# A change to a kernel

A Trainium2 kernel in raw Bass. Each change is traced through the code before it is run; then its result is given, and at the end why.

## The inputs

From the reference program:

~~~python
kernel_name = 'mk_macaron_d2_jaxref_r4_6ea76e'
~~~

The reference program's inputs, by name, type and shape:

~~~text
L0_attn_x: float32 [8, 1024, 256]
L0_attn_w_qkv: float32 [256, 768]
L0_attn_w_out: float32 [256, 256]
L0_attn_b_out: float32 [256]
L0_ffn_Wr: float32 [256, 8]
L0_ffn_br: float32 [8]
L0_ffn_W_up: float32 [4, 256, 682]
L0_ffn_b_up: float32 [4, 682]
L0_ffn_W_down: float32 [8, 682, 256]
L0_ffn_b_down: float32 [8, 256]
L1_attn_ln_gamma: float32 [256]
L1_attn_ln_beta: float32 [256]
L1_attn_in_proj_w: float32 [1024, 256]
L1_attn_conv_w: float32 [512, 1, 4]
L1_attn_conv_b: float32 [512]
L1_attn_x_proj_w: float32 [96, 512]
L1_attn_dt_proj_w: float32 [512, 64]
L1_attn_dt_proj_b: float32 [512]
L1_attn_A_log: float32 [512, 16]
L1_attn_D: float32 [512]
L1_attn_out_proj_w: float32 [256, 512]
L1_ffn_W_r: float32 [256, 256]
L1_ffn_W_k: float32 [256, 256]
L1_ffn_W_v: float32 [256, 256]
L1_ffn_mu_r: float32 [256]
L1_ffn_mu_k: float32 [256]
~~~

## The kernel

This version passes the check below. Parts that the changes do not touch are left out, as marked.

~~~python
import concourse.bass as bass
from concourse import mybir
from contextlib import ExitStack
fp32 = mybir.dt.float32
bf16 = mybir.dt.bfloat16
i32 = mybir.dt.int32
ACT = mybir.ActivationFunctionType
ALU = mybir.AluOpType
AX = mybir.AxisListType
P = 128
B, L, D = 8, 1024, 256
N_TOK = B * L
LT = L // P
DH = D // P
TILES = N_TOK // P
BANK = 512
EPS = 1e-5
E, GS, F = 8, 2, 682
CAP = N_TOK // E
NG = E // GS
FT = 6
FR = F - (FT - 1) * P
ROW = D + E
def hold(eng, sem, value, passed):
    eng.wait_ge(sem, value)
    eng.sem_inc(passed, 1)
class Link:
    def __init__(self, eng, sem):
        self.eng, self.sem, self.base, self.n = eng, sem, 0, 0
# ... lines 30 to 40 left out
class Pool_:
# ... lines 42 to 48 left out
    def sb(self, name, shape, dt=fp32):
        return self.ctx.enter_context(self.nc.sbuf_tensor(f"{self.stage}_{name}", shape, dt))
    def ps(self, name, shape, dt=fp32):
        return self.ctx.enter_context(self.nc.psum_tensor(f"{self.stage}_{name}", shape, dt))
    def sem(self, name):
        self.all_sems.append(self.nc.alloc_semaphore(f"{self.stage}_{name}"))
        return self.all_sems[-1]
    def sems(self, name, n=2):
        return [self.sem(f"{name}{u}") for u in range(n)]
# ... lines 58 to 64 left out
        ins = dve.bn_aggr(mv[:, t, :], stats[:, t, :])
# ... lines 66 to 71 left out
        ins = dve.tensor_scalar(xn[:, t, :], x[:, t, :], mv[:, t, 0:1], rstd[:, t:t + 1],
                                ALU.subtract, ALU.mult)
# ... lines 74 to 82 left out
def moe(nc, tag, x_in, x_out, xn_dram, st_dram, Wr, br, Wup, bup, Wdown, bdown, consts, front=None):
# ... lines 84 to 90 left out
def moe_router(nc, tag, x_in, x_out, xn_dram, Wr, br, consts, logit, front):
    with ExitStack() as ctx:
        a = Pool_(nc, ctx, tag)
        NX, NO, NN, NPS = 5, 4, 3, 8
        ident = a.sb("ident", [P, P])
# ... lines 96 to 106 left out
        ident_loaded, wr_loaded, fills_ready = a.sem("ident_loaded"), a.sem("wr_loaded"), a.sem("fills_ready")
# ... lines 108 to 111 left out
        if front:
# ... lines 113 to 117 left out
            xb_ready, o_ready, y_ready = a.sem("xb_ready"), a.sem("o_ready"), a.sem("y_ready")
        USES = [(b, "o", k) for b in range(2) for k in range(4)] if front else []
        for b_ in range(B):
# ... lines 121 to 124 left out
        def bank(b, kind, k):
            return ps[order_of[(b, kind, k)] % NPS]
        with nc.Block() as block:
# ... lines 128 to 260 left out
            def _(dve):
                def summed(b):
                    dve.wait_ge(xb_ready, b + 1)
                    for k in range(4):
                        dve.wait_ge(o_ready, 4 * b + k + 1)
                        y = xt[b % NX][:, 2 * k:2 * k + 2, :].rearrange("p t d -> p (t d)")
                        dve.tensor_tensor(y, y, bank(b, "o", k)[:, :], ALU.add).then_inc(y_ready, 1)
# ... lines 268 to 314 left out
def moe_choose(nc, tag, xn_dram, st_dram, consts, logit, slots):
    with ExitStack() as ctx:
        a = Pool_(nc, ctx, tag)
        ident = a.sb("ident", [P, P])
# ... lines 319 to 345 left out
        lo = a.sb("lo", [P, 512], bf16)
# ... lines 347 to 355 left out
        consts_loaded = a.sem("consts_loaded")
# ... lines 357 to 360 left out
        pos_ready, posT_ready = a.sem("pos_ready"), a.sem("posT_ready")
# ... lines 362 to 364 left out
        with nc.Block() as block:
# ... lines 366 to 419 left out
            def _(dve):
# ... lines 421 to 485 left out
                for u in range(2):
                    r, v = slice(NH_ * u, NH_ * (u + 1)), slice(8 * u, 8 * (u + 1))
                    link.inc(dve.scalar_tensor_tensor(slots[r, :, :], psO[r, :, v, 1], float(P), idf[r, :, :],
# ... lines 489 to 494 stand in the diff
    with ExitStack() as ctx:
        a = Pool_(nc, ctx, tag)
        ident = a.sb("ident", [P, P])
# ... lines 498 to 503 stand in the diff
        gate = a.sb("gate", [P, NT, HT])
        y = [a.sb(f"y{u}", [P, HT, D]) for u in range(2)]
        psT = [a.ps(f"psT{k}", [P, BANK]) for k in range(2)]
        psU = [a.ps(f"psU{k}", [P, BANK]) for k in range(4)]
        psD = [a.ps(f"psD{k}", [P, BANK]) for k in range(2)]
        ident_loaded, bu_loaded, ones_ready = a.sem("ident_loaded"), a.sem("bu_loaded"), a.sem("ones_ready")
        wup_loaded, wdn_loaded = a.sems("wup_loaded", NG), a.sems("wdn_loaded", E)
        g_loaded = a.sems("g_loaded", AHEAD)
        psT_ready, gT_ready = a.sem("psT_ready"), a.sem("gT_ready")
# ... lines 513 to 530 stand in the diff
                for u in range(2):
                    pool.memset(mid[u][:, FT - 1, :], 1.0).then_inc(ones_ready, 1)
                def gather(n):
# ... lines 534 to 537 left out
                    for j in range(HT):
                        k = HT * (n % 2) + j
                        pool.indirect_dma_start(
                            out=g[u][:, j, :], out_offset=None, in_=xn_dram,
                            in_offset=bass.IndirectOffsetOnAxis(ap=slots[:, e, k:k + 1], axis=0)).then_inc(g_loaded[u], 16)
                def add(n):
# ... lines 544 to 548 left out
                    for j in range(HT):
                        k = HT * u + j
                        pool.indirect_dma_start(
                            out=x_out, out_offset=bass.IndirectOffsetOnAxis(ap=slots[:, e, k:k + 1], axis=0),
                            in_=y[u][:, j, :], in_offset=None, compute_op=ALU.add).then_inc(y_added[u], 16)
                for n in range(AHEAD):
                    gather(n)
                for n in range(NT):
                    add(n)
                    if n + AHEAD < NT:
                        gather(n + AHEAD)
                for v in range(2):
                    pool.wait_ge(y_added[v], 16 * HT * E)
# ... lines 562 to 577 stand in the diff
                    u = n % 2
                    for h in range(DH):
                        dve.wait_ge(psT_ready, DH * n + h + 1)
                        dve.tensor_copy(gT[u][:, h, :], psT[h][:, :]).then_inc(gT_ready, 1)
                    dve.tensor_scalar(gate[:, n, :], g[n % AHEAD][:, :, D + n // 2], 0.5, None, ALU.mult).then_inc(gate_ready, 1)
# ... lines 583 to 601 left out
            def _(pe):
                def turn(n):
                    u = n % AHEAD
                    pe.wait_ge(g_loaded[u], 16 * HT * (n // AHEAD + 1))
                    for h in range(DH):
                        if n:
                            pe.wait_ge(gT_ready, DH * (n - 1) + h + 1)
                        for j in range(HT):
                            ins = pe.transpose(psT[h][:, j * P:(j + 1) * P], g[u][:, j, h * P:(h + 1) * P], ident[:, :])
                        ins.then_inc(psT_ready, 1)
                def up(n):
# ... lines 613 to 639 stand in the diff
                for n in range(NT):
                    up(n)
# ... lines 642 to 654 left out
def qkv(nc, tag, x_in, qs, ks, vs, Wqkv, consts):
    with ExitStack() as ctx:
        a = Pool_(nc, ctx, tag)
        ident = a.sb("ident", [P, P])
# ... lines 659 to 675 left out
        consts_loaded, fills_ready = a.sem("consts_loaded"), a.sem("fills_ready")
# ... lines 677 to 683 left out
        with nc.Block() as block:
# ... lines 685 to 712 left out
            def _(act):
                def turned(b, k):
# ... lines 715 to 850 left out
def attention(nc, tag, qs, ks, vs, oT, rdd, consts):
    with ExitStack() as ctx:
# ... lines 853 to 870 left out
        on = [a.sb(f"on{u}", [P, L]) for u in range(2)]
# ... lines 872 to 875 left out
        consts_loaded, ones_ready = a.sem("consts_loaded"), a.sem("ones_ready")
# ... lines 877 to 903 left out
        AHEAD = 1.3
# ... lines 905 to 1143 left out
def channel_mix(nc, tag, x_in, x_out, WrT, WkT, WvT, mu, consts):
    with ExitStack() as ctx:
        a = Pool_(nc, ctx, tag)
        ident = a.sb("ident", [P, P])
# ... lines 1148 to 1151 left out
        NX, NPS = 5, 8
# ... lines 1153 to 1159 left out
        before = a.sb("before", [P, 2, DH, L])
# ... lines 1161 to 1165 left out
        xo = [a.sb(f"xo{u}", [P, LT // 2, BANK]) for u in range(2)]
# ... lines 1167 to 1176 left out
        USES = [(b, "t", k) for b in range(2) for k in range(4)]
        for b_ in range(B):
# ... lines 1179 to 1181 left out
        def bank(b, kind, k):
            return ps[order_of[(b, kind, k)] % NPS]
        with nc.Block() as block:
# ... lines 1185 to 1221 left out
            def _(act):
# ... lines 1223 to 1227 left out
                def turned(b):
# ... lines 1229 to 1375 left out
DI, NS, TAPS, DTR = 512, 16, 4, 64
IT_ = DI // P
XR = DTR + 2 * NS
EPS2 = 1e-6
DG = 32
NB = P // DG
NQ = NS // NB
UPB = IT_ * NQ * NB
def mamba_inputs(nc, tag, x_in, x_res, dd, dud, bcd, ucd, zsd, w, consts):
    with ExitStack() as ctx:
        a = Pool_(nc, ctx, tag)
        ident = a.sb("ident", [P, P])
# ... lines 1388 to 1397 left out
        NX, NCV, NPS, NDU = 3, 3, 4, 3
# ... lines 1399 to 1410 left out
        uc = [a.sb(f"uc{u}", [P, IT_, L]) for u in range(2)]
        xd = a.sb("xd", [XR, L])
        dl = [[a.sb(f"dl{u}_{j}", [P, L]) for j in range(IT_)] for u in range(2)]
        pos = [a.sb(f"pos{j}", [P, L]) for j in range(IT_)]
        du = [a.sb(f"du{u}", [P, L]) for u in range(NDU)]
        ps = [a.ps(f"ps{k}", [P, L]) for k in range(NPS)]
        consts_loaded, fills_ready = a.sem("consts_loaded"), a.sem("fills_ready")
        x_loaded, xr_stored = a.sems("x_loaded", NX), a.sem("xr_stored")
# ... lines 1419 to 1423 left out
        c0_ready, c_step, cv_ready, uc_ready = (a.sem(n) for n in ("c0_ready", "c_step", "cv_ready", "uc_ready"))
# ... lines 1425 to 1430 stand in the diff
        for b_ in range(B):
            USES += [(b_, k, j) for k, j in (("u", 1), ("z", 0), ("u", 2), ("z", 1), ("u", 3), ("z", 2), ("z", 3))]
            if b_ + 1 < B:
                USES += [(b_ + 1, "t", 0), (b_ + 1, "t", 1)]
            USES += [(b_, "xp", 0)]
            if b_ + 1 < B:
                USES += [(b_ + 1, "u", 0)]
            USES += [(b_, "dt", j) for j in range(IT_)]
# ... lines 1439 to 1444 stand in the diff
                def load(b):
                    sp.dma_start(xt[b % NX][:, :, :], rows(x_in, b)).then_inc(x_loaded[b % NX], 16)
                def residual(b):
                    sp.wait_ge(xr_ready, b + 1)
# ... lines 1449 to 1455 stand in the diff
                for dst, src in ((ident[:, :], consts["ident"]), (vec[:, :], w["vec"]),
                                 (w_in[:, :, :], w["w_in"].rearrange("(h p) e -> p h e", p=P))):
                    sp.dma_start(dst, src).then_inc(consts_loaded, 16)
                load(1)
                for dst, src in ((w_x[:, :, :], w["w_x"].rearrange("(h p) e -> p h e", p=P)), (w_dt[:, :], w["w_dt"])):
                    sp.dma_start(dst, src).then_inc(consts_loaded, 16)
# ... lines 1462 to 1494 left out
            def _(pool):
                pool.memset(neg_half[:, :], -0.5).then_inc(fills_ready, 1)
                pool.wait_ge(fills_ready, 1)
                def scales(b):
# ... lines 1499 to 1509 left out
                    pool.tensor_tensor(vr[:, :], v, r1[:, :], ALU.mult).then_inc(p_step, 1)
                    pool.tensor_scalar(one_r[b % 2][:, :], r1[:, :], 1.0, None, ALU.add).then_inc(scales_ready, 1)
                    pool.wait_ge(p_step, n + 3)
                    pool.tensor_tensor(vrr[:, :], vr[:, :], r1[:, :], ALU.mult).then_inc(p_step, 1)
                    pool.tensor_tensor(mr[b % 2][:, :], m, r1[:, :], ALU.mult).then_inc(scales_ready, 1)
                    pool.wait_ge(p_step, n + 4)
                    pool.tensor_scalar(veps2[:, :], vrr[:, :], EPS2, None, ALU.add).then_inc(p_step, 1)
                    pool.wait_ge(p_step, n + 5)
# ... lines 1518 to 1542 stand in the diff
                    if b >= 2 and h == 0:
                        act.wait_ge(z_ready, IT_ * (b - 1))
                    act.wait_ge(t_ready, DH * b + h + 1)
                    act.activation(hT[b % 2][:, h, :], ps[place(b, "t", h)][:, :], ACT.Identity,
                                   scale=gamma(h), bias=beta(h)).then_inc(hT_ready, 1)
                def tap_last(b, j):
# ... lines 1549 to 1552 left out
                    act.activation(cv[n % NCV][:, :], ps[place(b, "u", j)][:, :], ACT.Identity,
# ... lines 1554 to 1621 left out
            def _(dve):
# ... lines 1623 to 1682 left out
                for b in range(B):
# ... lines 1684 to 1694 left out
                    if b + 3 < B:
# ... lines 1696 to 1701 stand in the diff
                    b, kind, j = use
                    if kind == "u":
                        pe.wait_ge(cv_ready, IT_ * b + j + 1)
                    elif kind == "z":
                        pe.wait_ge(zs_ready, IT_ * b + j + 1)
                    elif kind == "t":
                        pe.wait_ge(hT_ready, DH * b + j + 1)
                    elif kind == "xp":
                        pe.wait_ge(xd_ready, b + 1)
                    else:
                        pe.wait_ge(pos_ready, IT_ * b + j + 1)
# ... lines 1713 to 1752 left out
def mamba_scan(nc, tag, dd, dud, bcd, yd, w_alog, consts):
# ... lines 1754 to 1758 left out
    with ExitStack() as ctx:
        a = Pool_(nc, ctx, tag)
        gsum = a.sb("gsum", [P, DG])
        ident = a.sb("ident", [P, P])
# ... lines 1763 to 1766 left out
        dlt = [a.sb(f"dlt{v}", [P, NB, L]) for v in range(2)]
        duT = [a.sb(f"duT{v}", [P, NC, P]) for v in range(2)]
        du = a.sb("du", [P, L])
        dA = [a.sb(f"dA{k}", [P, L]) for k in range(2)]
        hs = [a.sb(f"hs{k}", [P, L]) for k in range(2)]
        hc = [a.sb(f"hc{k}", [P, L]) for k in range(2 * NB)]
# ... lines 1773 to 1779 stand in the diff
        diag_ready, diag_begun = a.sem("diag_ready"), a.sem("diag_begun")
        dA_ready, dB_ready, scanned, weighed = a.sem("dA_ready"), a.sem("dB_ready"), a.sem("scanned"), a.sem("weighed")
        summed, ys_ready, ys_stored, passed = a.sem("summed"), a.sem("ys_ready"), a.sem("ys_stored"), a.sem("passed")
        SCANNED0, WEIGHED0, SUMMED0, YS0 = 4, 10, 2, 1
        BEFORE = 1
        def place(n, u):
            return n + NS if u and n < TWICE else n
        def due(n, c):
            if n < TWICE:
                return T_B + 2 + (n * NC + c) * 40 // (TWICE * NC)
            if n < 2 * NB:
# ... lines 1791 to 1794 left out
        TURN_AT = {T_B: 0, **{SU * j + T_U: j + 1 for j in range(IT_)}}
        TURNS = len(TURN_AT)
        def turn_count(t, last):
            return 2 + t - (1 if last else 0)
        def order(last):
            out = []
            for k in range(UPB):
                out.append(("unit", k))
                if k in TURN_AT and not (last and TURN_AT[k] in (0, IT_)):
                    out.append(("turn", TURN_AT[k]))
            return out
        def sequences(eng, step):
            with eng.Fori(0, B // 2 - 1) as i:
# ... lines 1808 to 1811 left out
        with nc.Block() as block:
            @block.sync
# ... lines 1814 to 1819 stand in the diff
                    sp.dma_start(dlt[j % 2][DG * k:DG * (k + 1), :, :],
                                 dd[b][j * P:(j + 1) * P, :].rearrange("(r d) t -> d r t", d=DG)).then_inc(dlt_loaded[j % 2], 16)
                def weights(b, g):
                    for k in range(NB):
                        n = NS + NB * g + k
                        sp.dma_start(ct[DG * k:DG * (k + 1), g, :],
                                     bcd[b][n:n + 1, :].to_broadcast([DG, L])).then_inc(ct_loaded[g], 16)
                def inputs(b, j, count):
                    hold(sp, turned, count, passed)
                    sp.dma_start(du[:, :], dud[b][j * P:(j + 1) * P, :]).then_inc(du_loaded, 16)
# ... lines 1830 to 1852 stand in the diff
            @block.scalar
            def _(act):
                act.wait_ge(consts_loaded, 48)
                act.activation(aneg[:, :], aneg[:, :], ACT.Exp).then_inc(a_step, 1)
                act.wait_ge(a_step, 1)
                act.mul(aneg[:, :], aneg[:, :], -1.0).then_inc(a_step, 1)
                act.sem_inc(ys_ready, YS0)
                act.sem_inc(ys_stored, 16)
                act.wait_ge(a_step, 2)
                def block_(n, c, u):
                    ins = act.activation(diag[:, place(n, u), c, :], ident[:, :], ACT.Copy, scale=bt[u][:, c, n:n + 1])
# ... lines 1864 to 1908 left out
                act.wait_ge(diag_begun, sum(n >= NB for n, c in MADE_FIRST))
                act.sem_inc(diag_ready, sum(n >= NB and c == NC - 1 for n, c in MADE_FIRST))
# ... lines 1911 to 1914 left out
            def _(pe):
                pe.wait_ge(consts_loaded, 48)
                pe.sem_inc(summed, SUMMED0)
                def turn_b(s, loads):
                    hold(pe, du_loaded, 16 * loads, passed)
# ... lines 1920 to 1929 stand in the diff
                    for c in range(NC):
                        for m in range(NB):
                            ins = pe.matmul(psB[s][DG * m:DG * (m + 1), c * P:(c + 1) * P],
                                            duT[j % 2][:, c, DG * r:DG * (r + 1)],
                                            diag[:, place(NB * g + m, u), c, :], start=True, stop=True)
                    ins.then_inc(dB_ready, 1)
                def sums(b, G):
                    g = G % NQ
                    pe.wait_ge(weighed, WEIGHED0 + UPB * b + NB * (G + 1))
                    if g == 0:
                        pe.wait_ge(ys_ready, YS0 + IT_ * b + G // NQ + 1)
                    for c in range(0, L, BANK):
                        for r in range(NB):
                            ins = pe.matmul(psY[DG * r:DG * (r + 1), c:c + BANK], gsum[:, :],
                                            hc[NB * (g % 2) + r][:, c:c + BANK], start=(g == 0), stop=(g == NQ - 1))
                    ins.then_inc(summed, 1)
                def step(b, u, last):
                    uses = order(last)
                    before = order(False)
                    for i, (kind, x) in enumerate(uses):
# ... lines 1950 to 1953 left out
                            pe.wait_ge(scanned, SCANNED0 + UPB * b - UPB * back + y + 1)
# ... lines 1955 to 1961 stand in the diff
                            pe.wait_ge(turn_copied, TURNS * b + (turn_count(j, last) + 1 if j else 2))
                        if j == 0 and q % NB == 0:
                            pe.wait_ge(diag_ready, NS * b + NB * (q // NB + 1))
                        unit(x, s, u, j)
                        G = (x - LAG_ - NB + 1) // NB
# ... lines 1967 to 1973 stand in the diff
                        pe.matmul(psY[DG * r:DG * (r + 1), c:c + BANK], gsum[:, :], hc[r][:, c:c + BANK], start=True, stop=False)
                sequences(pe, step)
                sums(B - 1, UPB // NB - 1)
            @block.vector
            def _(dve):
                dve.sem_inc(scanned, SCANNED0)
                dve.wait_ge(turn_copied, 1)
                dve.wait_ge(consts_loaded, 48)
                for n, c in MADE_FIRST:
                    if n >= NB:
                        dve.tensor_scalar(diag[:, n, c, :], ident[:, :], bt[0][:, c, n:n + 1], None, ALU.mult).then_inc(diag_begun, 1)
# ... lines 1985 to 2009 left out
def mamba_mix(nc, tag, x_res, yd, ucd, zsd, w_outT, d_vec, x_out, WrT, WkT, WvT, mu, consts):
    with ExitStack() as ctx:
        a = Pool_(nc, ctx, tag)
        ident = a.sb("ident", [P, P])
# ... lines 2014 to 2019 left out
        NX, NPS = 4, 8
        g = [a.sb(f"g{u}", [P, IT_, L]) for u in range(2)]
        uc = [a.sb(f"uc{j}", [P, L]) for j in range(IT_)]
# ... lines 2023 to 2030 left out
        before = a.sb("before", [P, 2, DH, L])
# ... lines 2032 to 2035 left out
        y = a.sb("y", [P, LT // 2, BANK])
        xo = [a.sb(f"xo{u}", [P, LT // 2, BANK]) for u in range(2)]
        ps = [a.ps(f"ps{k}", [P, BANK]) for k in range(NPS)]
        w_loaded, mu_loaded, ident_loaded, mix_w_loaded = (a.sem(n) for n in ("w_loaded", "mu_loaded", "ident_loaded", "mix_w_loaded"))
        dv_loaded, omu_ready, fills_ready = a.sem("dv_loaded"), a.sem("omu_ready"), a.sem("fills_ready")
        g_loaded, zs_loaded = a.sems("g_loaded", IT_), a.sems("zs_loaded", IT_)
        x_loaded, xo_stored = a.sems("x_loaded", NX), a.sems("xo_stored")
        skip_ready, gated, o_ready, sum_ready = (a.sem(n) for n in ("skip_ready", "gated", "o_ready", "sum_ready"))
        bn_ready, stats_ready, veps_ready, rstd_ready = (a.sem(n) for n in ("bn_ready", "stats_ready", "veps_ready", "rstd_ready"))
        xn_ready, t_ready, xT_ready = a.sem("xn_ready"), a.sem("t_ready"), a.sem("xT_ready")
        before_ready, mix_ready = a.sem("before_ready"), a.sem("mix_ready")
# ... lines 2047 to 2059 stand in the diff
        with nc.Block() as block:
            @block.sync
            def _(sp):
                def load(b):
# ... lines 2064 to 2076 stand in the diff
                for b in range(3):
                    load(b)
                for b in range(B):
# ... lines 2080 to 2082 left out
                    sp.dma_start(rows(x_out, b), xo[b % 2][:, :, :].rearrange("p c (j d) -> p (c j) d", d=D)).then_inc(xo_stored[b % 2], 16)
                for u in range(2):
                    sp.wait_ge(xo_stored[u], 16 * (B // 2))
            @block.gpsimd
# ... lines 2087 to 2093 stand in the diff
                        pool.wait_ge(skip_ready, IT_ * b + j + 1)
                        pool.tensor_tensor(g[b % 2][:, j, :], g[b % 2][:, j, :], zs[j][:, :], ALU.mult).then_inc(gated, 1)
                def rstds(b):
                    pool.wait_ge(stats_ready, b + 1)
                    pool.tensor_scalar(veps[:, :], mv[:, :, 1], EPS, None, ALU.add).then_inc(veps_ready, 1)
# ... lines 2099 to 2105 left out
                for b in range(B):
# ... lines 2107 to 2112 left out
                    for c in range(4):
                        pool.wait_ge(y_ready, 4 * b + c + 1)
                        pool.tensor_tensor(xo[b % 2][:, c, :], y[:, c, :],
                                           xt[b % NX][:, 2 * c:2 * c + 2, :].rearrange("p t d -> p (t d)"),
                                           ALU.add).then_inc(xo_ready, 1)
            @block.scalar
            def _(act):
                act.dma_start(dv[:, :], d_vec).then_inc(dv_loaded, 16)
                act.dma_start(w[:, :, :], w_outT.rearrange("(h p) e -> p h e", p=P)).then_inc(w_loaded, 16)
                act.dma_start(ident[:, :], consts["ident"]).then_inc(ident_loaded, 16)
# ... lines 2123 to 2129 stand in the diff
                        act.wait_ge(mix_ready, 4 * b)
                    for k in range(2 * DH):
                        h, q = k // 2, k % 2
                        act.wait_ge(t_ready, 4 * b + k + 1)
                        act.copy(xT[:, h, 1 + q * BANK:1 + (q + 1) * BANK], bank(b, "t", k)[:, :]).then_inc(xT_ready, 1)
# ... lines 2135 to 2147 left out
                for b in range(B):
# ... lines 2149 to 2156 left out
                    for c in range(4):
# ... lines 2158 to 2160 left out
                        act.activation(sg[:, c, :], bank(b, "r", c)[:, :], ACT.Sigmoid).then_inc(sg_ready, 1)
                    if b + 1 < B:
                        turned(b + 1)
                        shifted(b + 1)
            @block.vector
            def _(dve):
                dve.wait_ge(mu_loaded, 16)
                dve.tensor_scalar(omu[:, :, :], mus[:, :, :], -1.0, 1.0, ALU.mult, ALU.add).then_inc(omu_ready, 1)
                dve.wait_ge(dv_loaded, 16)
                def skips(b):
                    for j in range(IT_):
                        dve.wait_ge(g_loaded[j], 32 * (b + 1))
                        dve.scalar_tensor_tensor(g[b % 2][:, j, :], uc[j][:, :], dv[:, j:j + 1], g[b % 2][:, j, :],
                                                 ALU.mult, ALU.add).then_inc(skip_ready, 1)
                def summed(b, k):
                    if k == 0:
                        dve.wait_ge(x_loaded[b % NX], 16 * (b // NX + 1))
                        if b:
                            dve.wait_ge(stats_ready, b)
                    dve.wait_ge(o_ready, 4 * b + k + 1)
                    x = xt[b % NX][:, 2 * k:2 * k + 2, :].rearrange("p t d -> p (t d)")
                    dve.tensor_tensor(x, x, bank(b, "o", k)[:, :], ALU.add).then_inc(sum_ready, 1)
                    dve.wait_ge(sum_ready, 4 * b + k + 1)
                    for t in (2 * k, 2 * k + 1):
                        dve.bn_stats(stats[:, t, :], xt[b % NX][:, t, :]).then_inc(bn_ready, 1)
# ... lines 2186 to 2193 left out
                def normed(b):
# ... lines 2195 to 2198 left out
                    for t in range(LT):
                        dve.tensor_scalar(xn[:, t, :], xt[b % NX][:, t, :], mv[:, t, 0:1],
                                          rstd[:, t:t + 1], ALU.subtract, ALU.mult).then_inc(xn_ready, 1)
                def mixed(b, k):
# ... lines 2203 to 2206 left out
                    dve.scalar_tensor_tensor(mix[:, m, h, :], xT[:, h, 1:1 + L], mus[:, m, h:h + 1],
                                             before[:, m, h, :], ALU.mult, ALU.add).then_inc(mix_ready, 1)
                skips(0)
                for k in range(4):
# ... lines 2211 to 2227 stand in the diff
                        dve.wait_ge(sg_ready, 4 * b + c + 1)
                        dve.wait_ge(v_ready, 4 * b + c + 1)
                        dve.scalar_tensor_tensor(y[:, c, :], bank(b, "v", c)[:, :], 0.5, sg[:, c, :],
                                                 ALU.mult, ALU.mult).then_inc(y_ready, 1)
                        if b + 1 < B:
                            mixed(b + 1, c)
                        if b + 2 < B:
                            summed(b + 2, c)
# ... lines 2236 to 2238 left out
            def _(pe):
# ... lines 2240 to 2262 left out
                def by_row(dst, src, wt, c, ready):
                    for j in range(2):
                        t = 2 * c + j
                        for h in range(DH):
                            ins = pe.matmul(dst[:, j * D:(j + 1) * D], src[:, h, t * P:(t + 1) * P],
# ... lines 2268 to 2274 stand in the diff
                    if kind == "o":
                        outputs(dst, b, k)
                    elif kind == "t":
# ... lines 2278 to 2280 left out
                    elif kind == "k":
# ... lines 2282 to 2306 left out
def laid_out(inputs):
# ... lines 2308 to 2313 left out
    bu = np.zeros((NG, FT * P), np.float32)
# ... lines 2315 to 2333 left out
def build(nc, x, out, w, c):
# ... lines 2335 to 2344 left out
    dd, dud, ucd, zsd = (dram(n, [B, DI, L]) for n in ("dd", "dud", "ucd", "zsd"))
    yd = dram("yd", [1 + B, DI, L])
# ... lines 2347 to 2364 left out
        return nc.dram_tensor(name, a.shape, mybir.dt.from_np(a.dtype), kind="ExternalInput").ap()
# ... lines 2366 to 2371 left out
~~~

## The check

Each version is built for the chip and then run in the instruction-level simulator with its race detector on. The run must end, and the outputs must be finite and agree with the reference within bounds. A version can fail by a data race, a semaphore race, a deadlock, NaN or inf, wrong values, a read of memory that it has not written, or a refusal by the build. The simulator fills memory that was never written with NaN and refuses most reads of bytes that still belong to an earlier tile. The race detector takes semaphore waits and drains, with what follows from them, as order. Queue order serves between TensorE's matmuls and transposes, except in the row-tile case below; on another engine it does not order a compute instruction's write after an earlier compute instruction's read, whatever the distance. It also counts as data races, when nothing orders them, two engines on one PSUM bank and 32-partition quadrant, reads included; two matmuls from different row tiles of one tiling mode into one bank and quadrant; and two Pool instructions in which different Q7 cores both read or both write the same 16 partitions, the cores being counted from each operand's start partition. A wait on an engine's compute instruction covers its earlier compute instructions. Most reads of SBUF or PSUM bytes last written under another tensor's name are refused, padding included.

## Change 1, to the kernel above

~~~diff
--- before.py
+++ after.py
@@ -489,6 +489,7 @@
                                                       ALU.mult, ALU.add))
                 link.wait()
 def moe_ffn(nc, tag, x_out, xn_dram, Wup, bup, Wdown, bdown, consts, slots):
+    HI = 64
     HALF, HT = 512, 4
     NT = 2 * E
     AHEAD = 4
@@ -498,6 +499,8 @@
         wup = a.sb("wup", [P, NG, DH, F])
         bu = a.sb("bu", [P, NG, FT])
         wdn = a.sb("wdn", [P, E, FT, D])
+        wdn_hi = a.sb("wdn_hi", [P, E, D])
+        bu_hi = a.sb("bu_hi", [P, NG * FT])
         g = [a.sb(f"g{u}", [P, HT, ROW]) for u in range(AHEAD)]
         gT = [a.sb(f"gT{u}", [P, DH, HALF]) for u in range(2)]
         mid = [a.sb(f"mid{u}", [P, FT, HALF]) for u in range(2)]
@@ -513,18 +516,30 @@
         up_ready, mid_ready = a.sem("up_ready"), a.sem("mid_ready")
         down_ready, y_ready, gate_ready = a.sem("down_ready"), a.sem("y_ready"), a.sem("gate_ready")
         y_added = a.sems("y_added")
+        def up_count(n, f):
+            e, u = n // 2, n % 2
+            return 2 * FT * e + (2 * (FT - 1) + u if f == FT - 1 else (FT - 1) * u + f) + 1
+        def place(n, f):
+            e, u = n // 2, n % 2
+            return ((2 * FT - 1) * e + (2 * (FT - 1) if f == FT - 1 else (FT - 1) * u + f)) % 4
+        def freed(n, f):
+            e, m = n // 2, (2 * (FT - 1) if f == FT - 1 else (FT - 1) * (n % 2) + f) - 4
+            return 2 * FT * e + m + 1 if m >= 0 else 2 * FT * (e - 1) + m + 2 * FT - 1 + (2 if m == -1 else 1)
         with nc.Block() as block:
             @block.sync
             def _(sp):
                 sp.dma_start(ident[:, :], consts["ident"]).then_inc(ident_loaded, 16)
                 sp.dma_start(bu[:, :, :].rearrange("p g f -> p (g f)"), bup).then_inc(bu_loaded, 16)
+                sp.dma_start(bu_hi[HI:HI + FR, :], bup[0:FR, :]).then_inc(bu_loaded, 16)
                 for e in range(E):
                     if e % GS == 0:
                         sp.dma_start(wup[:, e // GS, :, :],
                                      Wup.rearrange("g (h p) f -> g p h f", p=P)[e // GS]).then_inc(wup_loaded[e // GS], 16)
                     for dst, src in ((wdn[:, e, 0:FT - 1, :], Wdown[:, 0:(FT - 1) * P, :].rearrange("e (j p) d -> e p j d", p=P)),
                                      (wdn[0:FR, e, FT - 1, :], Wdown[:, (FT - 1) * P:F, :]),
-                                     (wdn[FR:FR + 1, e, FT - 1, :], bdown.rearrange("e (o d) -> e o d", o=1))):
+                                     (wdn[FR:FR + 1, e, FT - 1, :], bdown.rearrange("e (o d) -> e o d", o=1)),
+                                     (wdn_hi[HI:HI + FR, e, :], Wdown[:, (FT - 1) * P:F, :]),
+                                     (wdn_hi[HI + FR:HI + FR + 1, e, :], bdown.rearrange("e (o d) -> e o d", o=1))):
                         sp.dma_start(dst, src[e]).then_inc(wdn_loaded[e], 16)
             @block.gpsimd
             def _(pool):
@@ -562,16 +577,21 @@
             @block.scalar
             def _(act):
                 act.wait_ge(ones_ready, 2)
-                act.wait_ge(bu_loaded, 16)
+                act.wait_ge(bu_loaded, 32)
+                def inner(n, f):
+                    u, grp = n % 2, n // (2 * GS)
+                    act.wait_ge(up_ready, up_count(n, f))
+                    lo, r = (HI, FR) if f == FT - 1 and u else (0, FR if f == FT - 1 else P)
+                    bias = bu_hi[lo:lo + r, grp * FT + f:grp * FT + f + 1] if lo else bu[0:r, grp, f:f + 1]
+                    act.activation(mid[u][lo:lo + r, f, :], psU[place(n, f)][lo:lo + r, :], ACT.Silu, bias=bias).then_inc(mid_ready, 1)
                 for n in range(NT):
-                    u, grp = n % 2, n // (2 * GS)
                     if n >= 2:
                         act.wait_ge(down_ready, 2 * (n - 1))
-                    for f in range(FT):
-                        r = P if f < FT - 1 else FR
-                        act.wait_ge(up_ready, FT * n + f + 1)
-                        act.activation(mid[u][0:r, f, :], psU[(FT * n + f) % 4][0:r, :], ACT.Silu,
-                                       bias=bu[0:r, grp, f:f + 1]).then_inc(mid_ready, 1)
+                    for f in range(FT - 1):
+                        inner(n, f)
+                    if n % 2:
+                        inner(n - 1, FT - 1)
+                        inner(n, FT - 1)
             @block.vector
             def _(dve):
                 def take(n):
@@ -613,27 +633,35 @@
                     u, grp = n % 2, n // (2 * GS)
                     pe.wait_ge(gT_ready, DH * n + DH)
                     pe.wait_ge(wup_loaded[grp], 16)
-                    for f in range(FT):
-                        r, m = P if f < FT - 1 else FR, FT * n + f
-                        if m >= 4:
-                            pe.wait_ge(mid_ready, m - 3)
+                    for f in range(FT - 1):
+                        if freed(n, f) > 0:
+                            pe.wait_ge(mid_ready, freed(n, f))
                         for h in range(DH):
-                            ins = pe.matmul(psU[m % 4][0:r, :], wup[:, grp, h, f * P:f * P + r], gT[u][:, h, :],
+                            ins = pe.matmul(psU[place(n, f)][:, :], wup[:, grp, h, f * P:(f + 1) * P], gT[u][:, h, :],
                                             start=(h == 0), stop=(h == DH - 1))
                         ins.then_inc(up_ready, 1)
+                    if u:
+                        pe.wait_ge(mid_ready, freed(n, FT - 1))
+                        for h in range(DH):
+                            for v in range(2):
+                                ins = pe.matmul(psU[place(n, FT - 1)][HI * v:HI * v + FR, :], wup[:, grp, h, (FT - 1) * P:F],
+                                                gT[v][:, h, :], start=(h == 0), stop=(h == DH - 1))
+                                if h == DH - 1:
+                                    ins.then_inc(up_ready, 1)
                 def down(n):
                     e, u = n // 2, n % 2
-                    pe.wait_ge(mid_ready, FT * (n + 1))
-                    pe.wait_ge(wdn_loaded[e], 48)
+                    pe.wait_ge(mid_ready, 2 * FT * e + 2 * FT - 1 + u)
+                    pe.wait_ge(wdn_loaded[e], 16 * 5)
                     for k in range(2):
                         if n:
                             pe.wait_ge(y_ready, 2 * (n - 1) + k + 1)
                         for j in range(2):
                             t = 2 * k + j
                             for f in range(FT):
-                                r = P if f < FT - 1 else FR + 1
-                                ins = pe.matmul(psD[k][:, j * D:(j + 1) * D], mid[u][0:r, f, t * P:(t + 1) * P],
-                                                wdn[0:r, e, f, :], start=(f == 0), stop=(f == FT - 1))
+                                lo, r = (HI * u, FR + 1) if f == FT - 1 else (0, P)
+                                wd = wdn_hi[lo:lo + r, e, :] if lo else wdn[0:r, e, f, :]
+                                ins = pe.matmul(psD[k][:, j * D:(j + 1) * D], mid[u][lo:lo + r, f, t * P:(t + 1) * P],
+                                                wd, start=(f == 0), stop=(f == FT - 1))
                         ins.then_inc(down_ready, 1)
                 pe.wait_ge(ident_loaded, 16)
                 turn(0)
@@ -1425,6 +1453,7 @@
         zs_ready, xd_ready = a.sem("zs_ready"), a.sem("xd_ready")
         ab_ready, ex_ready, ln_ready, pos_ready = (a.sem(n) for n in ("ab_ready", "ex_ready", "ln_ready", "pos_ready"))
         dl_ready, du_ready = a.sem("dl_ready"), a.sem("du_ready")
+        dl_last, du_last = a.sem("dl_last"), a.sem("du_last")
         zs_stored, uc_stored, xd_stored = a.sems("zs_stored", IT_), a.sems("uc_stored"), a.sem("xd_stored")
         dl_stored, du_stored = a.sems("dl_stored"), a.sems("du_stored", NDU)
         USES = [(0, "t", 0), (0, "t", 1), (0, "u", 0)]
@@ -1439,6 +1468,21 @@
         order_of = {use: i for i, use in enumerate(USES)}
         def place(b, kind, j):
             return order_of[(b, kind, j)] % NPS
+        def summed(b):
+            return dl_ready if b < B - 1 else dl_last
+        def multiplied(b):
+            return du_ready if b < B - 1 else du_last
+        def made(b, j):
+            return IT_ * b + j + 1 if b < B - 1 else j + 1
+        def deltas(eng, b, j):
+            n = IT_ * b + j
+            eng.wait_ge(ln_ready, n + 1)
+            eng.wait_ge(pos_ready, n + 1)
+            eng.tensor_tensor(dl[b % 2][j][:, :], pos[j][:, :], dl[b % 2][j][:, :], ALU.add).then_inc(summed(b), 1)
+            eng.wait_ge(summed(b), made(b, j))
+            if n >= NDU:
+                eng.wait_ge(du_stored[n % NDU], 16 * (n // NDU))
+            eng.tensor_tensor(du[n % NDU][:, :], dl[b % 2][j][:, :], uc[b % 2][:, j, :], ALU.mult).then_inc(multiplied(b), 1)
         with nc.Block() as block:
             @block.sync
             def _(sp):
@@ -1449,7 +1493,7 @@
                     sp.dma_start(rows(x_res, b), xr[:, :, :]).then_inc(xr_stored, 16)
                 def deltas(b, j):
                     n = IT_ * b + j
-                    sp.wait_ge(du_ready, n + 1)
+                    sp.wait_ge(multiplied(b), made(b, j))
                     sp.dma_start(dd[b][j * P:(j + 1) * P, :], dl[b % 2][j][:, :]).then_inc(dl_stored[b % 2], 16)
                     sp.dma_start(dud[b][j * P:(j + 1) * P, :], du[n % NDU][:, :]).then_inc(du_stored[n % NDU], 16)
                 load(0)
@@ -1518,25 +1562,14 @@
                     pool.tensor_tensor(r2[:, :], veps2[:, :], neg_half[:, :], ALU.pow).then_inc(r2_ready, 1)
                     pool.wait_ge(r2_ready, b + 1)
                     pool.tensor_tensor(r12[b % 2][:, :], r1[:, :], r2[:, :], ALU.mult).then_inc(scales_ready, 1)
-                def deltas(b, j):
-                    n = IT_ * b + j
-                    pool.wait_ge(ln_ready, n + 1)
-                    pool.wait_ge(pos_ready, n + 1)
-                    pool.tensor_tensor(dl[b % 2][j][:, :], pos[j][:, :], dl[b % 2][j][:, :], ALU.add).then_inc(dl_ready, 1)
-                    pool.wait_ge(dl_ready, n + 1)
-                    if n >= NDU:
-                        pool.wait_ge(du_stored[n % NDU], 16 * (n // NDU))
-                    pool.tensor_tensor(du[n % NDU][:, :], dl[b % 2][j][:, :], uc[b % 2][:, j, :], ALU.mult).then_inc(du_ready, 1)
                 scales(0)
                 scales(1)
                 for b in range(B):
                     if b:
                         for j in range(IT_):
-                            deltas(b - 1, j)
+                            deltas(pool, b - 1, j)
                     if b + 2 < B:
                         scales(b + 2)
-                for j in range(IT_):
-                    deltas(B - 1, j)
             @block.scalar
             def _(act):
                 def turned(b, h):
@@ -1696,6 +1729,8 @@
                         gathered(b + 3)
                     if b + 2 < B:
                         residual(b + 2)
+                for j in range(IT_):
+                    deltas(dve, B - 1, j)
             @block.tensor
             def _(pe):
                 def released(use):
@@ -1773,7 +1808,7 @@
         ys = a.sb("ys", [P, L])
         psB = [a.ps(f"psB{k}", [P, L]) for k in range(3)]
         psY = a.ps("psY", [P, L])
-        consts_loaded, a_step = a.sem("consts_loaded"), a.sem("a_step")
+        consts_loaded, a_step, first_loaded = a.sem("consts_loaded"), a.sem("a_step"), a.sem("first_loaded")
         ct_loaded = a.sems("ct_loaded", NQ)
         dlt_loaded, du_loaded = a.sems("dlt_loaded"), a.sem("du_loaded")
         turned, turn_copied = a.sem("turned"), a.sem("turn_copied")
@@ -1814,6 +1849,7 @@
             def _(sp):
                 sp.dma_start(ident[:, :], consts["ident"]).then_inc(consts_loaded, 16)
                 sp.dma_start(du[0:NS, :], bcd[0][0:NS, :]).then_inc(du_loaded, 16)
+                sp.dma_start(dA[1][:, :], dud[0][0:P, :]).then_inc(first_loaded, 16)
                 sp.dma_start(gsum[:, :], consts["gsum"]).then_inc(consts_loaded, 16)
                 sp.dma_start(aneg[:, :], w_alog).then_inc(consts_loaded, 16)
                 def deltas(b, j, k):
@@ -1830,23 +1866,25 @@
                 def step(b, u, last):
                     for j in range(IT_):
                         s = SU * j
-                        if j == 0 and not last:
+                        more = j < IT_ - 1 or not last
+                        rows_first = j == 0 and not last
+                        if rows_first:
                             hold(sp, turned, TURNS * b + 2, passed)
                             sp.dma_start(du[0:NS, :], bcd[b + 1][0:NS, :]).then_inc(du_loaded, 16)
-                        if j < IT_ - 1 or not last:
+                        elif more:
+                            inputs(b + (j + 1) // IT_, (j + 1) % IT_, TURNS * b + turn_count(j + 1, last))
+                        if more:
                             for k in range(NB):
+                                if rows_first and k == NB - 1:
+                                    inputs(b, 1, TURNS * b + turn_count(1, last))
                                 hold(sp, scanned, SCANNED0 + UPB * b + s + 3 * k, passed)
                                 deltas(b + (j + 1) // IT_, (j + 1) % IT_, k)
-                        if j < IT_ - 1 or not last:
-                            inputs(b + (j + 1) // IT_, (j + 1) % IT_, TURNS * b + turn_count(j + 1, last))
                     if not last:
                         for g in range(NQ):
                             hold(sp, weighed, WEIGHED0 + UPB * b + SU * (IT_ - 1) + NB * (g + 1), passed)
                             weights(b + 1, g)
                 for k in range(NB):
                     deltas(0, 0, k)
-                sp.wait_ge(turned, 1)
-                sp.dma_start(du[:, :], dud[0][0:P, :]).then_inc(du_loaded, 16)
                 for g in range(NQ):
                     weights(0, g)
                 sequences(sp, step)
@@ -1920,10 +1958,9 @@
                     for c in range(NC):
                         ins = pe.transpose(psB[s][:, c * NS:(c + 1) * NS], du[0:NS, c * P:(c + 1) * P], ident[0:NS, 0:NS])
                     ins.then_inc(turned, 1)
-                def turn_u(s, loads):
-                    hold(pe, du_loaded, 16 * loads, passed)
+                def turn_u(s, src):
                     for c in range(NC):
-                        ins = pe.transpose(psB[s][:, c * P:(c + 1) * P], du[:, c * P:(c + 1) * P], ident[:, :])
+                        ins = pe.transpose(psB[s][:, c * P:(c + 1) * P], src[:, c * P:(c + 1) * P], ident[:, :])
                     ins.then_inc(turned, 1)
                 def unit(k, s, u, j):
                     g, r = k % SU // NB, k % NB
@@ -1955,7 +1992,12 @@
                         else:
                             pe.wait_ge(turn_copied, TURNS * b - TURNS * back + turn_count(y, last and not back) + 1)
                         if kind == "turn":
-                            (turn_u if x else turn_b)(s, TURNS * b + turn_count(x, last) + 1)
+                            loads = TURNS * b + turn_count(x, last)
+                            if x:
+                                hold(pe, du_loaded, 16 * loads, passed)
+                                turn_u(s, du)
+                            else:
+                                turn_b(s, loads)
                             continue
                         j, q = x // SU, x % SU
                         if q == 0:
@@ -1967,7 +2009,8 @@
                         if (x - LAG_ - NB + 1) % NB == 0:
                             sums(b if G >= 0 else b - 1, G % (UPB // NB))
                 turn_b(0, 1)
-                turn_u(1, 2)
+                pe.wait_ge(first_loaded, 16)
+                turn_u(1, dA[1])
                 pe.wait_ge(weighed, WEIGHED0)
                 for c in range(0, L, BANK):
                     for r in range(NB):
@@ -2047,13 +2090,14 @@
         k_ready, kr_ready, ka_ready = a.sem("k_ready"), a.sem("kr_ready"), a.sem("ka_ready")
         r_ready, sg_ready, v_ready, y_ready = a.sem("r_ready"), a.sem("sg_ready"), a.sem("v_ready"), a.sem("y_ready")
         xo_ready = a.sem("xo_ready")
-        USES = [(b, kind, k) for b, kind in ((0, "o"), (0, "t"), (1, "o")) for k in range(4)]
+        USES = [(0, kind, k) for kind in "ot" for k in range(4)]
         for b_ in range(B):
             USES += [(b_, kind, k) for kind in "kr" for k in range(4)]
-            USES += [(b_ + 1, "t", k) for k in range(4) if b_ + 1 < B]
+            USES += [(1, "o", k) for k in range(4) if b_ == 0]
             for k in range(4):
                 USES += [(b_, "v", k)]
                 USES += [(b_ + 2, "o", k)] if b_ + 2 < B else []
+                USES += [(b_ + 1, "t", h) for h in range(4) if k == 0 and b_ + 1 < B]
         order_of = {use: i for i, use in enumerate(USES)}
         def bank(b, kind, k):
             return ps[order_of[(b, kind, k)] % NPS]
@@ -2064,13 +2108,17 @@
                     u = b % NX
                     if b >= NX:
                         sp.wait_ge(xo_ready, 4 * (b - NX + 1))
+                    if b >= 2:
+                        sp.wait_ge(o_ready, 4 * (b - 1))
+                    if b:
+                        for j in range(IT_):
+                            sp.dma_start(g[b % 2][:, j, :], yd[b][j * P:(j + 1) * P, :]).then_inc(g_loaded[j], 16)
                     for j in range(IT_):
-                        if b >= 2 and j == 0:
-                            sp.wait_ge(o_ready, 4 * (b - 1))
                         if b:
                             sp.wait_ge(skip_ready, IT_ * (b - 1) + j + 1)
                             sp.wait_ge(gated, IT_ * (b - 1) + j + 1)
-                        sp.dma_start(g[b % 2][:, j, :], yd[b][j * P:(j + 1) * P, :]).then_inc(g_loaded[j], 16)
+                        else:
+                            sp.dma_start(g[0][:, j, :], yd[0][j * P:(j + 1) * P, :]).then_inc(g_loaded[j], 16)
                         sp.dma_start(uc[j][:, :], ucd[b][j * P:(j + 1) * P, :]).then_inc(g_loaded[j], 16)
                         sp.dma_start(zs[j][:, :], zsd[b][j * P:(j + 1) * P, :]).then_inc(zs_loaded[j], 16)
                     sp.dma_start(xt[u][:, :, :], rows(x_res, b)).then_inc(x_loaded[u], 16)
@@ -2087,7 +2135,8 @@
             def _(pool):
                 pool.memset(neg_half[:, :], -0.5).then_inc(fills_ready, 1)
                 pool.memset(xT[:, :, 0:1], 0.0).then_inc(fills_ready, 1)
-                pool.wait_ge(fills_ready, 2)
+                pool.memset(xo[0][:, 0, :], 0.0).then_inc(fills_ready, 1)
+                pool.wait_ge(fills_ready, 3)
                 def gates(b):
                     for j in range(IT_):
                         pool.wait_ge(zs_loaded[j], 16 * (b + 1))
@@ -2123,7 +2172,7 @@
                 act.dma_start(mus[:, :, :].rearrange("p a h -> p (a h)"), mu).then_inc(mu_loaded, 16)
                 for d_, s_ in ((wk, WkT), (wr, WrT), (wv, WvT)):
                     act.dma_start(d_[:, :, :], s_.rearrange("(h p) d -> p h d", p=P)).then_inc(mix_w_loaded, 16)
-                act.wait_ge(fills_ready, 2)
+                act.wait_ge(fills_ready, 3)
                 act.wait_ge(omu_ready, 1)
                 def turned(b):
                     if b:
@@ -2211,17 +2260,19 @@
                     summed(0, k)
                 gathered(0)
                 normed(0)
-                skips(1)
                 for k in range(4):
                     mixed(0, k)
+                skips(1)
                 for k in range(4):
                     summed(1, k)
                 gathered(1)
                 for b in range(B):
-                    if b + 2 < B:
+                    if b + 2 < B and b:
                         skips(b + 2)
                     if b + 1 < B:
                         normed(b + 1)
+                    if b == 0:
+                        skips(2)
                     for c in range(4):
                         if b:
                             dve.wait_ge(xo_ready, 4 * (b - 1) + c + 1)
@@ -2268,7 +2319,21 @@
                                             wt[:, h, :], start=(h == 0), stop=(h == DH - 1))
                     ins.then_inc(ready, 1)
                 pe.wait_ge(w_loaded, 16)
+                pe.wait_ge(fills_ready, 3)
+                for k in range(4):
+                    pe.matmul(bank(0, "o", k)[:, :], xo[0][:, 0, 0:P], xo[0][:, 0, :], start=True, stop=False)
+                for j in range(IT_):
+                    pe.wait_ge(gated, j + 1)
+                    for k in range(4):
+                        for c in range(2):
+                            t = 2 * k + c
+                            ins = pe.matmul(bank(0, "o", k)[:, c * D:(c + 1) * D], g[0][:, j, t * P:(t + 1) * P], w[:, j, :],
+                                            start=False, stop=(j == IT_ - 1))
+                        if j == IT_ - 1:
+                            ins.then_inc(o_ready, 1)
                 for i, (b, kind, k) in enumerate(USES):
+                    if (b, kind) == (0, "o"):
+                        continue
                     dst = ps[i % NPS]
                     if i >= NPS:
                         released(*USES[i - NPS])
~~~

### Trace

1. The diff, hunk by hunk.
   - moe_ffn head: `HI`, new `wdn_hi`, `bu_hi`; helpers `up_count`, `place`, `freed` for banks `psU`, semaphores `up_ready`, `mid_ready`.
   - moe_ffn sync: extra loads on `bu_loaded` (now 32) and `wdn_loaded` (now 80).
   - moe_ffn scalar and tensor: the 42-row sixth chunk of both half-tiles shares one bank, at partitions 0 and 64; `down` reads row 64 for odd n.
   - mamba_inputs: `dl_last`, `du_last`; the last sequence's `deltas` moves from Pool to Vector; the sync wait follows.
   - mamba_scan: first `dud` load goes to `dA[1]` under `first_loaded`; `du_loaded` counts fall by one; `inputs` is issued earlier.
   - mamba_mix: `USES` reordered; sync `load` issues `g` before the waits; `xo[0]` zeroed, `fills_ready` 3; Vector `skips` moved; first outputs accumulated j by j onto zero matmuls.

2. moe_ffn banks. FR = 682 − 640 = 42. Each expert has 11 bank uses and 12 increments. `up_count(0,5)` = 11, `up_count(1,5)` = 12, matching the issue order h1v0, h1v1. `freed(1,5)`: position 10, m = 6, so 7, and position 6 is the seventh activation. `freed(2,3)`: m = −1, giving 0 − 1 + 11 + 2 = 12, both halves of the shared bank. `freed(2,0)` = 8, position 7. For e = 0 negative m gives at most 0, so no wait. Last expert: `freed(15,5)` = 84 + 7 = 91. The counts hold.

3. Is the shared bank a collision? ScalarE may read partitions 0–41 while TensorE writes 64–105. The Trainium skill's PSUM page says that different quadrants of one bank may be accessed together and that `first_mm` clears only the quadrants written. Quadrants 0–1 against 2–3 closes it.

4. moe_ffn operands. `mid[1]` row 106 holds 1.0 from the memset of all 128 partitions. `wdn_hi` rows 64–105 and 106 are loaded under `wdn_loaded[e]`, five DMAs, 80. `bu_hi[64:106]` has column `grp * FT + f`, the same layout as `bu`. Both `down` operands start at 64. Odd and even `down` use different row tiles of `psD[k]`, separated by `y_ready`. For odd n `up` rereads `gT[0]`; `turn(0)` alone precedes the loop, whose first statement is `up(n)`, so the next overwrite follows. The place of `down` in the loop is left out; `down(n)` for even n needs `up(n+1)` issued first, and no printed line contradicts that.

5. mamba_inputs, b = 7, n = 28 to 31. Does the Vector engine overwrite a live `du`? n = 28 uses slot 1 and waits 16·9, the stores of n = 1, 4, ..., 25. n = 30 uses slot 0 and waits 16·10, through n = 27. n = 31 waits for n = 28's store, which sync issues after `du_last` reaches 1. `dl_last` and `du_last` are incremented by Vector alone. The printed lines close this one.

6. mamba_scan counts. Loads into `du`: one in the prelude, then rows (2), u1 (3), u2 (4), u3 (5), next u0 (6). The turns wait for 5b + turn_count(x): x = 0 gives 2, x = 1 gives 3, x = 4 gives 6. Before the last step there are 5b + 1 loads, and its x = 1 waits for 5b + 2. Overwrites: rows wait `turned` 5b+2, u1 5b+3, u2 5b+4. Consistent. `inputs(b,1)` before the fourth delta needs only turn 0, at unit T_B. The first write of `dA[1]` after PE's transpose lies in left-out lines.

7. mamba_mix outputs. The zero matmuls read `xo[0][:, 0, :]`, memset by Pool and guarded by `fills_ready` 3; start=True sets every bit of banks 0–3. Pool's later write there waits for `y_ready`, which follows a later matmul. `o_ready` rises 1 to 4 in order of k. Banks: use 16 (o1) follows k0, use 22 (t1) follows r0_2, use 30 (v0_3) follows t1_0, which ScalarE copies after the sigmoids; no cycle in the printed lines. Pool's order of `rstds(1)` and `gates(2)` is left out.

8. mamba_mix `load`. The old loop waited `skip_ready, IT_ * (b - 1) + j + 1` before both DMAs on `g_loaded[j]`. The new lines are:
   `if b: for j in range(IT_): sp.dma_start(g[b % 2][:, j, :], ...).then_inc(g_loaded[j], 16)`, ahead of those waits.
   The consumer is `dve.wait_ge(g_loaded[j], 32 * (b + 1))`.
   Trip b = 0: `g[0]` and `uc[0]` DMAs each add 16 to `g_loaded[0]`, 32 when both land. Trip b = 1: `b >= NX` and `b >= 2` are false, so `g[1]` is issued at once, adding 16 more.

9. Can `skips(0)` pass its wait of 32 without `uc[0]`? g(0) + g(1) = 32 does it, with `uc[0]` outstanding. Is there an order among them? The skill's DMA page says completion is not FIFO per issuing engine, and that two DMAs in flight on one semaphore can fill each other's count. Nothing between the two trips waits on `skip_ready` now, so the question stays open in the faulty direction.

10. Middle trip b = 2: `o_ready` 4 proves `skips(0)` done, not `skips(1)`. `skips(1)` waits 64; g0, uc0, g1, g2 make 64 without uc1. Last trip b = 7: `o_ready` 24 proves `skips(5)`, while `skips(6)` waits 224 and g(7) may stand in for uc(6). The `g` buffers themselves are free by `o_ready`; the fault is the shared count.

11. Weighing. The `g_loaded[j]` wait can be met by different increments in every trip from the first, with all the lines printed. The possible stale read of `uc[j]` is its consequence, so a data-race report is second. The hidden orders in moe_ffn, mamba_scan and Pool rank lower. The forecast is a semaphore race on `g_loaded`.

Verdict before the run: it fails with a semaphore race (chance of passing: 5 in 100).

### Result

The version failed with a semaphore race.

~~~text
SemaphoreRace: DVE (I-43856) waits for semaphore $107 s3_g_loaded0 >= 32, which can be met by SP (I-43074) (incremented it to 16), SP (I-43075) (incremented it to 32) and also by SP (I-43075) (incremented it to 32), SP (I-43087) (incremented it to 48): on hardware the wait may pass after either.
~~~

## Why change 1 failed

Another version passed the same check. Against the failing version (the hunks that bear on the fault; one other is left out):

~~~diff
--- before.py
+++ after.py
@@ -2081,7 +2081,8 @@
         ps = [a.ps(f"ps{k}", [P, BANK]) for k in range(NPS)]
         w_loaded, mu_loaded, ident_loaded, mix_w_loaded = (a.sem(n) for n in ("w_loaded", "mu_loaded", "ident_loaded", "mix_w_loaded"))
         dv_loaded, omu_ready, fills_ready = a.sem("dv_loaded"), a.sem("omu_ready"), a.sem("fills_ready")
-        g_loaded, zs_loaded = a.sems("g_loaded", IT_), a.sems("zs_loaded", IT_)
+        g_loaded = [a.sems(f"g_loaded{u}", IT_) for u in range(2)]
+        uc_loaded, zs_loaded = a.sems("uc_loaded", IT_), a.sems("zs_loaded", IT_)
         x_loaded, xo_stored = a.sems("x_loaded", NX), a.sems("xo_stored")
         skip_ready, gated, o_ready, sum_ready = (a.sem(n) for n in ("skip_ready", "gated", "o_ready", "sum_ready"))
         bn_ready, stats_ready, veps_ready, rstd_ready = (a.sem(n) for n in ("bn_ready", "stats_ready", "veps_ready", "rstd_ready"))
@@ -2112,14 +2113,14 @@
                         sp.wait_ge(o_ready, 4 * (b - 1))
                     if b:
                         for j in range(IT_):
-                            sp.dma_start(g[b % 2][:, j, :], yd[b][j * P:(j + 1) * P, :]).then_inc(g_loaded[j], 16)
+                            sp.dma_start(g[b % 2][:, j, :], yd[b][j * P:(j + 1) * P, :]).then_inc(g_loaded[b % 2][j], 16)
                     for j in range(IT_):
                         if b:
                             sp.wait_ge(skip_ready, IT_ * (b - 1) + j + 1)
                             sp.wait_ge(gated, IT_ * (b - 1) + j + 1)
                         else:
-                            sp.dma_start(g[0][:, j, :], yd[0][j * P:(j + 1) * P, :]).then_inc(g_loaded[j], 16)
-                        sp.dma_start(uc[j][:, :], ucd[b][j * P:(j + 1) * P, :]).then_inc(g_loaded[j], 16)
+                            sp.dma_start(g[0][:, j, :], yd[0][j * P:(j + 1) * P, :]).then_inc(g_loaded[0][j], 16)
+                        sp.dma_start(uc[j][:, :], ucd[b][j * P:(j + 1) * P, :]).then_inc(uc_loaded[j], 16)
                         sp.dma_start(zs[j][:, :], zsd[b][j * P:(j + 1) * P, :]).then_inc(zs_loaded[j], 16)
                     sp.dma_start(xt[u][:, :, :], rows(x_res, b)).then_inc(x_loaded[u], 16)
                 for b in range(3):
@@ -2218,7 +2219,8 @@
                 dve.wait_ge(dv_loaded, 16)
                 def skips(b):
                     for j in range(IT_):
-                        dve.wait_ge(g_loaded[j], 32 * (b + 1))
+                        dve.wait_ge(g_loaded[b % 2][j], 16 * (b // 2 + 1))
+                        dve.wait_ge(uc_loaded[j], 16 * (b + 1))
                         dve.scalar_tensor_tensor(g[b % 2][:, j, :], uc[j][:, :], dv[:, j:j + 1], g[b % 2][:, j, :],
                                                  ALU.mult, ALU.add).then_inc(skip_ready, 1)
                 def summed(b, k):
~~~

`load(b)` for b ≥ 1 now issues `g[b % 2][:, j, :]` on `g_loaded[j]` ahead of `sp.wait_ge(skip_ready, IT_ * (b - 1) + j + 1)`. The only guards left in front, `b >= NX` and `b >= 2`, are false at b = 1.

For j = 0 the increments in issue order are the `g[0]` DMA to 16, the `uc[0]` DMA to 32 and the `g[1]` DMA to 48. These fit I-43074, I-43075 and I-43087: the twelve DMAs of the j loop in `load(0)` are I-43074 to I-43085, then comes `xt`, then I-43087. `skips(0)` waits for 32, so any two of the three satisfy it. The message's second set is `uc[0]` with `g[1]`, which leaves `g[0]` possibly not landed.

The passing kernel had the same count, but there `skip_ready` and `gated` stood before both DMAs of that j, so no later increment could arrive early.

The repair gives `g` one semaphore per buffer and j, and `uc` its own `uc_loaded[j]`. Reloading a `g` buffer is held by `o_ready`, reloading `uc[j]` by `skip_ready`, so each wait has one possible set of increments. That is a cure.

The rule is in the message and in the Trainium skill's DMA page: completion is not FIFO per issuing engine, and two DMAs in flight on one semaphore can fill each other's count, with stale data observed on trn2. On hardware `skips(0)` could read stale bytes; this version was not run there.

The trace in hindsight. The forecast was right, and steps 8 and 9 decided it by setting the early `g` issue against the wait of 32. Step 9 chose g(0) + g(1) with `uc[0]` outstanding; the message names `uc[0]` + `g[1]` with `g[0]` outstanding, another choice from the same three increments.

Step 10 recounts correctly: 64 without uc(1), and 224 = 14 · 16 without uc(6).

Step 11 is false in "in every trip from the first": `skips(7)` waits for 256, and only eight `g` and eight `uc` increments of 16 exist, so that wait needs all sixteen. The ambiguity covers `skips(0)` to `skips(6)`.

Steps 4, 6 and 7 rested partly on left-out lines. The other version's pass shows no failure from their moe_ffn, mamba_scan and Pool-order doubts, in the simulator only; one of its hunks is not printed, so it clears the failing version's lines there only if that hunk leaves them alone.

To carry over. When a DMA is moved ahead of the wait that held it behind the consumer of the previous round, recount its semaphore: if the next round's increment is ordered neither after the current wait nor after the increments that this wait counts, that wait no longer shows which transfers landed.
